# A change to a kernel

A Trainium2 kernel in raw Bass. Each change is traced through the code before it is run; then its result is given, and at the end why.

## The kernel

This version passes the check below. Parts that the changes do not touch are left out, as marked.

~~~python
from contextlib import ExitStack
import numpy as np
import concourse.bass as bass
from concourse import mybir
F32 = mybir.dt.float32
BF16 = mybir.dt.bfloat16
F32R = mybir.dt.float32r
ALU = mybir.AluOpType
ACT = mybir.ActivationFunctionType
AX = mybir.AxisListType
P = 128
D = 256
DC = D // P
T = 1024
KT = T // P
BANK = 512
EPS = 1e-5
FAR = -1e30
def wait(engine, sem, value):
    if not isinstance(value, int) or value > 0:
        engine.wait_ge(sem, value)
def tile_stats(nc, X, STATS, t):
    nc.vector.bn_stats(STATS[:, t, :], X[:, t, :])
def ln_scales(nc, STATS, MEAN, RS, tag, loads=None, consts=None):
    with ExitStack() as ctx:
        VE, DM, SD, R0, R1 = (STATS[:, :, i] for i in (0, 3, 1, 4, 2))
        var_ready = ctx.enter_context(nc.semaphore(f"var_ready_{tag}"))
        sd_ready = ctx.enter_context(nc.semaphore(f"sd_ready_{tag}"))
        with nc.Block() as block:
            if loads is not None:
                @block.sync
                def _(sp):
                    loads(sp)
            if consts is not None:
                @block.gpsimd
                def _(pool):
                    consts(pool)
            @block.vector
            def _(dve):
# ... lines 40 to 46 left out
                dve.drain()
                nc.vector.scalar_tensor_tensor(out=VE, in0=DM, scalar=0.25, in1=VE,
                                               op0=ALU.mult, op1=ALU.add).then_inc(var_ready, 1)
# ... lines 50 to 52 left out
                dve.drain()
                nc.vector.tensor_tensor(R1, R0, R0, ALU.mult)
                dve.drain()
                nc.vector.tensor_tensor(R1, R1, VE, ALU.mult)
                dve.drain()
                nc.vector.tensor_scalar(R1, R1, -0.5, 1.5, ALU.mult, ALU.add)
                dve.drain()
                nc.vector.tensor_tensor(RS[:, :], R0, R1, ALU.mult)
            @block.scalar
# ... lines 62 to 68 stand in the diff
    G = 4
    NPAIR = HH // 2
    PARTS_Q = (0, 0, 1)
# ... lines 72 to 76 left out
    NS = 2 * B
    MAXB = [((4, 0),), ((0, 0), (4, 1)), ((5, 0),), ((1, 0), (5, 1)), ((6, 0),), ((2, 0),), ((7, 0),), ((6, 1),),
            ((3, 0),), ((7, 1),)]
    GROUPS = [(g, c, kt) for g in range(2) for c in range(2) for kt in range(4 * (c + 1))]
    NG = len(GROUPS)
# ... lines 82 to 103 left out
    def pair_load(pair):
        parts = MAXB[pair[0][4]]
        return 0.48 + len(parts) * width(*parts[0]) / BANK
    def step(n):
        pieces = []
# ... lines 109 to 117 left out
        for units, at in ((ahead[:-4], turns), (ahead[-4:], projected), (value_units(n + 1), weighed)):
# ... lines 119 to 132 left out
        units = (maxima(0, 1)[EARLY:] if n == 0 else []) + maxima(n + 1, 0) + maxima(n + 1, 1)
# ... lines 134 to 150 left out
        n, (g, c, _) = i // NG, GROUPS[i % NG]
        return 4 * n + 2 * g + c
    EARLY = 12
# ... lines 154 to 163 left out
    MASKED = [i for i in range(NG * NS) if GROUPS[i % NG][2] // 4 == GROUPS[i % NG][1]]
    with ExitStack() as ctx:
        def sb(name, shape, dt=F32):
            return ctx.enter_context(nc.sbuf_tensor(name, shape, dt))
        def sem(name):
            return ctx.enter_context(nc.semaphore(name))
# ... lines 170 to 174 left out
        XT = sb("xnT", [P, DC, T])
# ... lines 176 to 180 left out
        XN = sb("xn", [P, 2, D])
        M2 = sb("maxima", [P, HH, 2 * KT])
        NM = sb("row_max", [P, 2, G * KT])
# ... lines 184 to 189 stand in the diff
        ST = [ctx.enter_context(nc.psum_tensor(f"scoresT{i}", [P, 2, BANK], F32)) for i in range(2)]
        PV = ctx.enter_context(nc.psum_tensor("pv", [P, BANK], F32))
        stack_d = nc.dram_tensor("stack_scratch", [2, 2, KR, HH, T], F32).ap()
        max_d = nc.dram_tensor("max_scratch", [2, 2, 2, G * KT, P], F32).ap()
        x_in = sem("x0_in")
        later_in = [sem(f"x{b}_in") for b in range(1, B)]
# ... lines 196 to 206 left out
        freed = {False: sem("front_free"), True: sem("front_free_act")}
# ... lines 208 to 225 left out
        def load_batch(queue, b, signal, parts=1):
# ... lines 227 to 230 left out
        block = ctx.enter_context(nc.Block())
# ... lines 232 to 295 left out
        def _(pool):
# ... lines 297 to 312 left out
            pool.wait_ge(values_filled, 1)
            pool.wait_ge(masks_made, 3)
# ... lines 315 to 326 stand in the diff
                if k >= 3:
                    pe.wait_ge(freed[BY_ACT[k - 3]], NFREE[k - 3])
# ... lines 329 to 387 left out
            def scores(i, pr):
# ... lines 389 to 393 left out
                bank = ST[pr]
# ... lines 395 to 423 left out
        def _(act):
# ... lines 425 to 442 left out
            def project(k, n, u):
                at, uses = (4 * n + u) % 3, (4 * n + u) // 3
                wait(act, parts_stored[at], 16 * 3 * uses)
                act.wait_ge(front_done, k + 1)
                nc.scalar.activation(PC[:, at, 0, :], F[k % 3][:, :], ACT.Copy).then_inc(rounded, 1)
            def exponential(i, pr):
                g, c, kt = GROUPS[i % NG]
                at = first_query(c, kt)
                act.wait_ge(scores_ready, 2 * i + pr + 1)
                if pr == 0:
# ... lines 453 to 458 stand in the diff
                    copy_out(phase(i) - 1)
            def deviations(i):
# ... lines 461 to 466 stand in the diff
                for c in range(DC):
                    nc.scalar.activation(turned[:, c], raw[:, c], ACT.Copy).then_inc(weights_turned, 1)
# ... lines 469 to 478 left out
        def _(dve):
            def stats(b):
                dve.wait_ge(later_in[b - 1] if b else x_in, 16 if b else 32)
                for t in range(KT):
                    tile_stats(nc, X, STATS, KT * b + t)
# ... lines 484 to 518 left out
            def norm(b, t):
                at = KT * b + t
                nc.vector.tensor_scalar(XN[:, t % 2, :], X[:, at, :], MEAN[:, at:at + 1], RS[:, at:at + 1],
                                        ALU.subtract, ALU.mult).then_inc(xn_ready, 1)
# ... lines 523 to 534 left out
            def row_max(k, n, g, pr, i, e):
                h = G * g + 2 * pr + e
                w, parts = width(*MAXB[i][0]), len(MAXB[i])
# ... lines 538 to 557 left out
            def add_out(k, ph):
# ... lines 559 to 571 left out
                if (hf, g) == (1, 1):
                    dve.drain()
# ... lines 574 to 576 left out
            for unit in FRONT:
# ... lines 578 to 585 left out
                if unit[0] == "o" and unit[1] % 4 == 0 and unit[1] // 4 in STATS_AT:
                    stats(STATS_AT[unit[1] // 4])
                if unit == ("o", LN_AT):
# ... lines 589 to 614 stand in the diff
                for s, r in PAIRS:
                    ps = bank(n)
                    for c in range(DC):
                        mm = nc.tensor.transpose(ps[:, c * P:(c + 1) * P],
                                                 WQ[:, c, s, 2 * r * KD:2 * (r + 1) * KD], ident[:, :])
                    mm.then_inc(filled, 1)
                    n += 1
                for s, r in PAIRS:
                    nc.tensor.transpose(bank(n)[:, 0:NK],
                                        KY[:, s, 2 * r:2 * (r + 1), :].rearrange("k h n -> k (h n)"),
                                        ident[0:NK, 0:NK]).then_inc(filled, 1)
                    n += 1
                for b in range(NB):
                    ps = bank(n)
# ... lines 629 to 631 left out
                    mm.then_inc(filled, 1)
                    n += 1
                for c in range(DC):
                    ps = bank(n)
                    for i, (s, r) in enumerate(PAIRS):
                        mm = nc.tensor.matmul(ps[:, i * P:(i + 1) * P], WQT[:, s, r, c * P:(c + 1) * P],
                                              KB[:, s, r, :], start=True, stop=True)
                    mm.then_inc(filled, 1)
                    n += 1
            @block.vector
# ... lines 642 to 685 stand in the diff
    NR = NE // NK
    FF = Wg.shape[1]
    FB = FF // P
    TT = 4
    TM = TT * P
    NM = B * KT // TT
    TOPK = 8
    ND = NB + FB
    with ExitStack() as ctx:
        def sb(name, shape, dt=F32):
# ... lines 696 to 712 stand in the diff
        SD = sb("silu_down", [P, NB, TM])
        GS = sb("silu_gate", [P, 2, TM])
        HT = sb("hiddenT", [P, FB, TM])
# ... lines 716 to 723 left out
        sizes = np.cumsum([0, DC * 2 * H * KD, 2 * H * KD, NB * D])
        WQ = early[:, sizes[0]:sizes[1]].rearrange("p (c s n) -> p c s n", c=DC, s=2)
        KY = early[0:NK, sizes[1]:sizes[2]].rearrange("p (s h n) -> p s h n", s=2, h=H)
# ... lines 727 to 732 stand in the diff
                sp.dma_start(WQ[:, c, :, :], Wq[c * P:(c + 1) * P, :].rearrange("p (s n) -> p s n", s=2))\
                  .then_inc(prep_in, 16)
            for s in range(2):
                sp.dma_start(KY[:, s, :, :], keys[:, :, s, :].rearrange("h k n -> k h n")).then_inc(prep_in, 16)
# ... lines 737 to 744 stand in the diff
        ALL_IN = 16 * len(moves)
        weights_in = sem("weights0_in")
        def later_loads(sp):
# ... lines 748 to 760 stand in the diff
        h_done = sem("h_done")
        td_ready = sem("td_ready")
# ... lines 763 to 772 left out
        out_done = sem("out_done")
        out_free = sem("out_free")
# ... lines 775 to 780 stand in the diff
        def ring(m):
            units = []
            for t in range(TT):
                units += [("w", m, t, a) for a in range(2)]
# ... lines 785 to 790 stand in the diff
                pe.wait_ge(xn_ready, TT * m + t + 1)
                for c in range(DC):
# ... lines 793 to 802 stand in the diff
                for e in range(4):
                    mm = nc.tensor.transpose(bank[:, e * P:(e + 1) * P],
                                             S[:, t, (4 * a + e) * P:(4 * a + e + 1) * P], ident[:, :])
                mm.then_inc(st_done, 1)
            def consumed(unit):
                kind, m, t, a = unit
# ... lines 809 to 815 stand in the diff
                    pe.wait_ge(dg_free, ND * (m + 1) - 1 + j)
                else:
                    consumed(units[j - 2])
                kind, n, t, a = units[j]
                if kind == "w":
                    turn_weights(R[j % 2], n, t, a)
                elif kind == "x":
# ... lines 823 to 857 stand in the diff
                else:
                    pe.wait_ge(out_free, TT * m + t - 1)
                for f in range(FB):
# ... lines 861 to 875 left out
                        ring_unit(m, per * t + j)
                    experts_out(m, t)
# ... lines 878 to 884 stand in the diff
                dense(m)
                outputs(m)
        @block.gpsimd
# ... lines 888 to 894 stand in the diff
                            pool.wait_ge(td_ready, m + 1)
                        wait(pool, masked, k - H + 1)
                        nc.gpsimd.tensor_tensor(A[:, h, :].rearrange("p (i j) -> p i j", i=NR),
                                                SM[:, m % 2, t, 0, h, 0:NR].unsqueeze(2).to_broadcast([P, NR, NK]),
                                                SM[:, m % 2, t, 1, h, :].unsqueeze(1).to_broadcast([P, NR, NK]),
                                                ALU.add).then_inc(a_ready, 1)
            def add_bias(m):
                pool.wait_ge(xn_ready, TT * (m + 1))
                xs = X[:, TT * m:TT * (m + 1), :]
                nc.gpsimd.tensor_tensor(xs, xs, bdr[:, :].unsqueeze(1).to_broadcast([P, TT, D]), ALU.add).then_inc(biased, 1)
# ... lines 905 to 910 left out
        @block.scalar
        def _(act):
# ... lines 913 to 926 stand in the diff
                    nc.scalar.activation(SD[:, n, :], R[n % 4][:, :], ACT.Silu).then_inc(dg_free, 1)
                else:
                    f = n - NB
                    wait(act, h_done, FB * m + f - 1)
# ... lines 931 to 935 left out
            def exp_pairs(m, t, h):
                T = TT * m + t
                act.wait_ge(a_ready, H * T + h + 1)
                if h < 2:
                    wait(act, summed, 3 * (T - 1) + h + 2)
                elif h == 2:
                    act.wait_ge(s_begun, T + 1)
                else:
                    act.wait_ge(summed, 3 * T + 1)
                nc.scalar.activation(E[h % 2][:, :], A[:, h, :], ACT.Exp, bias=NMX[:, H * t + h:H * t + h + 1])\
                   .then_inc(e_ready, 1)
                if h == 1:
                    act.wait_ge(masked, H * T + 1)
                    act.wait_ge(rz_ready, m + 1)
                    wait(act, st_done, 2 * (TT * (m - 1) + t + 1))
                    nc.scalar.activation(S[:, t, :], E[0][:, :], ACT.Copy, scale=RZ[:, H * t:H * t + 1])\
                       .then_inc(s_begun, 1)
# ... lines 953 to 963 stand in the diff
            exp_top(0)
            for k in range(TT * H):
                exp_pairs(0, k // H, k % H)
# ... lines 967 to 979 stand in the diff
        def _(dve):
            def norm(m, t):
                if t == 3:
                    dve.wait_ge(front_done, front_at(m, 0, 0))
                elif m:
                    dve.wait_ge(front_done, front_at(m - 1, 0, t or 3))
# ... lines 986 to 994 stand in the diff
            def candidates(m):
                dve.drain()
                shape = [P, TT * H, TOPK, TOPK]
                nc.vector.tensor_tensor(C[:, :, :, :], TOP[:, 0, :, :].unsqueeze(3).to_broadcast(shape),
                                        TOP[:, 1, :, :].unsqueeze(2).to_broadcast(shape), ALU.add)
                dve.drain()
# ... lines 1001 to 1003 left out
            def less_max(m):
                dve.drain()
                nc.vector.tensor_scalar(NMX[:, :], T8[:, :, 0], -1.0, None, ALU.mult)
                nc.vector.tensor_tensor(TD[:, :, :], T8[:, :, :], T8[:, :, 0:1].to_broadcast([P, TT * H, TOPK]), ALU.subtract)
                dve.drain()
                dve.sem_inc(td_ready, 1)
            def hidden(m, f):
                dve.wait_ge(u_done, FB * m + f + 1)
# ... lines 1012 to 1020 left out
            def mask(m, t, h):
                T = TT * m + t
# ... lines 1023 to 1026 left out
            def sum_up(m, t, h):
                T = TT * m + t
# ... lines 1029 to 1033 left out
                nc.vector.scalar_tensor_tensor(out=S[:, t, :], in0=E[h % 2][:, :], scalar=RZ[:, H * t + h:H * t + h + 1],
                                               in1=S[:, t, :], op0=ALU.mult, op1=ALU.add,
                                               accum_out=SUM[:, t:t + 1] if h == H - 1 else None).then_inc(summed, 1)
            def choose_head(m, t, h):
# ... lines 1038 to 1046 stand in the diff
                dve.drain()
                nc.vector.tensor_tensor(S[:, :, NE - 1], S[:, :, NE - 1], SUM[:, :], ALU.add).then_inc(s_ready, 1)
            def weigh(m, t, a):
                dve.wait_ge(st_done, 2 * (TT * m + t) + a + 1)
                dve.wait_ge(dg_free, ND * m + NB)
# ... lines 1052 to 1055 left out
            def add(m, t):
                if t == 0:
                    dve.wait_ge(biased, m + 1)
# ... lines 1059 to 1064 stand in the diff
                    top_sims(m + 1, t)
                for f in range(FB):
                    hidden(m, f)
                    if tops and f == 0:
                        candidates(m + 1)
                    if tops and 0 < f <= TT:
# ... lines 1071 to 1076 stand in the diff
                more = m + 1 < NM
                if more:
                    top_sum(m + 1)
                for t in range(TT):
                    if m or t:
                        weigh(m, t, 0)
                        weigh(m, t, 1)
                    if t:
# ... lines 1085 to 1103 stand in the diff
            less_max(0)
            for t in range(3):
                norm(2, t)
# ... lines 1107 to 1131 left out
def rotary_attention(nc, X, STATS, MEAN, RS, B, Wq, Wk, Wv, Wo, cos_d, sin_d, ident, later):
    HD = Wq.shape[0]
    half = HD // 2
    NT = B * KT
    GROUPS = [(4 * g, 4) for g in range(NT // 4 - 1)] + [(NT - 4, 2), (NT - 2, 1), (NT - 1, 1)]
# ... lines 1137 to 1140 left out
    FRONT_AT = {0: [("x", 0), ("x", 1)], 2: [("k", 0), ("q", 0)], 3: [("v", 0)],
# ... lines 1142 to 1144 left out
    def front_units(n):
        b, t = divmod(n, KT)
        units = [("v", 0, t)] if n < 2 else []
        if b + 1 < B:
            units = units + [(kind, b + 1, i) for kind, i in FRONT_AT.get(t, [])]
# ... lines 1150 to 1162 left out
    with ExitStack() as ctx:
        def sb(name, shape, dt=F32):
            return ctx.enter_context(nc.sbuf_tensor(name, shape, dt))
        def sem(name):
            return ctx.enter_context(nc.semaphore(name))
        RAW = sb("w_raw", [P, 4, D])
# ... lines 1169 to 1173 left out
        XT = sb("xnT1", [P, DC, T])
# ... lines 1175 to 1185 left out
        R = [ctx.enter_context(nc.psum_tensor(f"ring1_{i}", [P, BANK], F32)) for i in range(3)]
# ... lines 1187 to 1220 left out
        block = ctx.enter_context(nc.Block())
# ... lines 1222 to 1233 left out
        def _(sp):
            later.load(sp, W1R)
# ... lines 1236 to 1343 left out
        def _(pool):
            def rotate(kind, b, i):
                n = r_count(kind, b, i)
                tok = slice(i * BANK, (i + 1) * BANK)
                pool.wait_ge(sw_ready, 2 * n)
                nc.gpsimd.tensor_tensor(SW[:, n % 2, :], SW[:, n % 2, :], SIN[:, tok], ALU.mult).then_inc(sin_ready, 1)
                pool.wait_ge(sin_ready, n)
                pool.wait_ge(rc_ready, n)
                nc.gpsimd.tensor_tensor(QK[:, SIDES.index(kind), b % 2, tok], RC[:, n % 2, :], SW[:, n % 2, :], ALU.add)\
                  .then_inc(rope_ready, 1)
            later.clear()
            pool.wait_ge(rot_in, 32)
            for kind, i in FRONT_FIRST:
                if kind in SIDES:
                    rotate(kind, 0, i)
            for n in range(NT):
                for kind, b, i in front_units(n):
                    if kind in SIDES:
                        rotate(kind, b, i)
        @block.scalar
        def _(act):
            def swap(kind, b, i):
                n = r_count(kind, b, i)
                bank = bank_of((kind, b, i))
# ... lines 1368 to 1371 left out
            def exps(n):
                act.wait_ge(max_ready, n + 1)
                wait(act, t_done, 2 * (n - 1))
                nc.scalar.activation(PQ[:, n % 2, :], SC[n % 2][:, :], ACT.Exp, bias=NMX[:, n % 2:n % 2 + 1],
                                     accum_out=ZS[:, n % KT:n % KT + 1]).then_inc(exp_done, 1)
# ... lines 1377 to 1404 left out
        def _(dve):
# ... lines 1406 to 1415 left out
            def norm(b, i):
                wait(dve, x_done, x_count(b, i) - 2)
                for k in range(2):
                    at = KT * b + 2 * i + k
                    op = nc.vector.tensor_scalar(XN[:, i % 2, k, :], X[:, at, :], MEAN[:, at:at + 1], RS[:, at:at + 1],
                                                 ALU.subtract, ALU.mult)
                op.then_inc(xn_ready, 1)
# ... lines 1423 to 1453 left out
            def add(unit):
                _, start, size = unit
                z = slice(start % KT, start % KT + size)
                dve.wait_ge(exp_done, start + size)
                nc.vector.reciprocal(RZ[:, z], ZS[:, z]).then_inc(recip_ready, 1)
                dve.wait_ge(y_done, y_count(start))
                dve.wait_ge(recip_ready, y_count(start))
                for i in range(size):
                    n = start + i
                    nc.vector.scalar_tensor_tensor(out=X[:, n, :], in0=bank_of(unit)[:, i * D:(i + 1) * D],
                                                   scalar=RZ[:, n % KT:n % KT + 1], in1=X[:, n, :],
                                                   op0=ALU.mult, op1=ALU.add).then_inc(x_added, 1)
            def stats(unit):
                _, start, size = unit
                for n in range(start, start + size):
                    dve.wait_ge(x_added, n + 1)
                    tile_stats(nc, X, STATS, n)
# ... lines 1471 to 1494 left out
class MixtureWeights:
    def __init__(self, nc, ctx, Wm, bm, emb, W1, b1, W2, b2, Wo, bo):
        def sb(name, shape, dt=F32):
            return ctx.enter_context(nc.sbuf_tensor(name, shape, dt))
        self.nc = nc
        self.HD, self.E = emb.shape
        self.I = W1.shape[2]
# ... lines 1502 to 1533 left out
    def split(self, dve, raw):
        low = slice(2 * self.HD, 4 * self.HD)
        dve.wait_ge(self.weights_in, self.all_in)
        self.nc.vector.tensor_copy(self.w1s[:, :, :], raw[:, :, :]).then_inc(self.rounded, 1)
        dve.wait_ge(self.rounded, 1)
        self.nc.vector.tensor_tensor(self.w1s[low, :, :], raw[low, :, :], self.w1s[low, :, :].bitcast(F32), ALU.subtract)
def mixture_ffn(nc, X, STATS, MEAN, RS, B, weights, out, ident):
    HD, E, I, G = weights.HD, weights.E, weights.I, weights.G
    HC = D // P
    H = G * HC
    TT = 4
    TM = TT * P
    NM = B * KT // TT
    NU = HC * E
    NP = 2 * NU
    HPB = 3
    GE, GGROUPS = 4, 4
    NG = NU // GE
    with ExitStack() as ctx:
        def sb(name, shape, dt=F32):
            return ctx.enter_context(nc.sbuf_tensor(name, shape, dt))
        def sem(name):
            return ctx.enter_context(nc.semaphore(name))
# ... lines 1557 to 1559 left out
        XT = sb("xnT2", [P, DC, TM])
# ... lines 1561 to 1580 left out
        stored = sem("x_stored")
# ... lines 1582 to 1600 left out
        block = ctx.enter_context(nc.Block())
# ... lines 1602 to 1604 left out
        FRONT_AT = dict(zip((0, 1, 2, 3, 4, 5, 6, 7, 8, 9, 10, 11, 12, 13, 18, 19, 20, 22), FRONT))
# ... lines 1606 to 1750 left out
        def _(pool):
# ... lines 1752 to 1767 left out
            def sum_up(m, par):
                pool.wait_ge(xn_ready, TT * (m + 1))
                xs = X[:, TT * m:TT * (m + 1), :]
# ... lines 1771 to 1808 left out
        def _(dve):
            dve.sem_inc(misc_free, 1)
            dve.sem_inc(y_ready, 1)
            def norm(m, half, _):
                for t in range(2 * half, 2 * half + 2):
                    nc.vector.tensor_scalar(XN[:, t, :], X[:, TT * m + t, :], MEAN[:, TT * m + t:TT * m + t + 1],
                                            RS[:, TT * m + t:TT * m + t + 1], ALU.subtract, ALU.mult).then_inc(xn_ready, 1)
# ... lines 1816 to 1825 left out
            def split(m, h, _):
                dve.drain()
                nc.vector.tensor_tensor(PCH[:, h, 1, :], HX[:, h, :], PCH[:, h, 0, :].bitcast(F32), ALU.subtract)\
                  .then_inc(slices_ready, 1)
# ... lines 1830 to 1906 left out
def make_ident(nc, ident):
    with ExitStack() as ctx:
        zeroed = ctx.enter_context(nc.semaphore("ident_zeroed"))
        made = ctx.enter_context(nc.semaphore("ident_made"))
        with nc.Block() as block:
            @block.gpsimd
            def _(pool):
                nc.gpsimd.memset(ident[:, :], 0.0).then_inc(zeroed, 1)
                pool.wait_ge(zeroed, 1)
                nc.gpsimd.affine_select(out=ident[:, :], in_=ident[:, :], compare_op=ALU.not_equal, fill=1.0,
                                        base=0, pattern=[[-1, P]], channel_multiplier=1).then_inc(made, 1)
                pool.wait_ge(made, 1)
def program(nc, a, out):
    B = a["L0_attn_x"].shape[0]
    NT = B * KT
    with ExitStack() as ctx:
        X = ctx.enter_context(nc.sbuf_tensor("x_tiles", [P, NT, D], F32))
        MEAN = ctx.enter_context(nc.sbuf_tensor("ln_mean", [P, NT], F32))
        RS = ctx.enter_context(nc.sbuf_tensor("ln_rstd", [P, NT], F32))
# ... lines 1926 to 1935 stand in the diff
                         a["rotation_cos"], a["rotation_sin"], ident, later)
        mixture_ffn(nc, X, STATS, MEAN, RS, B, later, out, ident)
_INS = ["L0_attn_x", "L0_attn_Wq", "L0_attn_Wk", "L0_attn_Wv",
# ... lines 1939 to 1944 left out
def kernel(**inputs):
# ... lines 1946 to 1955 left out
    shape = inputs["L0_attn_x"].shape
# ... lines 1957 to 1963 left out
~~~

## The check

Each version is built for the chip and then run in the instruction-level simulator with its race detector on. The run must end, and the outputs must be finite and agree with the reference within bounds. A version can fail by a data race, a semaphore race, a deadlock, NaN or inf, wrong values, a read of memory that it has not written, or a refusal by the build. The simulator fills memory that was never written with NaN and refuses most reads of bytes that still belong to an earlier tile.

## Change 1, to the kernel above

~~~diff
--- before.py
+++ after.py
@@ -62,7 +62,41 @@
             def _(act):
                 act.wait_ge(var_ready, 1)
                 nc.scalar.activation(SD, VE, ACT.Sqrt).then_inc(sd_ready, 1)
-def causal_attention(nc, x, X, STATS, MEAN, RS, B, Wq, Wk, Wv, ident):
+class DenseParts:
+    COLS = 64
+    SLOTS = 6
+    def __init__(self, nc, ctx, Wg, Wu):
+        self.nc = nc
+        self.weights = Wg, Wu
+        self.FB = Wg.shape[1] // P
+        self.DOWN = 8
+        self.UNITS = self.DOWN + 2 * self.FB
+        self.scratch = nc.dram_tensor("dense_scratch", [self.UNITS, P, 2, DC, P], F32).ap()
+        self.pieces = [(i, f, c, h) for i in range(2) for f in range(self.FB) for c in range(DC)
+                       for h in range(P // self.COLS)]
+        self.raw_in = ctx.enter_context(nc.semaphore("dense_raw_in"))
+        self.high_made = ctx.enter_context(nc.semaphore("dense_high_made"))
+        self.low_made = ctx.enter_context(nc.semaphore("dense_low_made"))
+        self.stored = ctx.enter_context(nc.semaphore("dense_stored"))
+        self.down_stored = ctx.enter_context(nc.semaphore("down_stored"))
+    def load_piece(self, pool, raw, k):
+        i, f, c, h = self.pieces[k]
+        wait(pool, self.low_made, k)
+        pool.dma_start(raw[:, :], self.weights[i][c * P:(c + 1) * P, f * P + h * self.COLS:f * P + (h + 1) * self.COLS])\
+            .then_inc(self.raw_in, 16)
+    def high_part(self, act, raw, parts, k):
+        act.wait_ge(self.raw_in, 16 * (k + 1))
+        wait(act, self.stored, 16 * k)
+        self.nc.scalar.activation(parts[:, 0, :], raw[:, :], ACT.Copy).then_inc(self.high_made, 1)
+    def low_part(self, pool, raw, parts, k):
+        i, f, c, h = self.pieces[k]
+        pool.wait_ge(self.high_made, k + 1)
+        self.nc.gpsimd.tensor_tensor(parts[:, 1, :], raw[:, :], parts[:, 0, :].bitcast(F32), ALU.subtract)\
+            .then_inc(self.low_made, 1)
+        pool.wait_ge(self.low_made, k + 1)
+        pool.dma_start(self.scratch[self.DOWN + 2 * f + i, :, :, c, h * self.COLS:(h + 1) * self.COLS],
+                       parts[:, :, :].bitcast(F32)).then_inc(self.stored, 16)
+def causal_attention(nc, x, X, STATS, MEAN, RS, B, Wq, Wk, Wv, ident, dense):
     H, HS = Wq.shape[0], Wq.shape[2]
     HH = H // 2
     HV = HS + 1
@@ -184,6 +218,9 @@
         MP = sb("max_parts", [G * KT, 2, P], F32R)
         OS = sb("outT", [P, 2, BANK])
         RZ = sb("recip_sum", [P, 4, G])
+        RAW = sb("dense_raw", [P, dense.COLS])
+        PARTS = sb("dense_pieces", [P, 2, dense.COLS], F32R)
+        EVERY = len(MASKED) // len(dense.pieces)
         WS = [PT[:, 0, i, :].rearrange("p (c f h d) -> p c f d h", c=DC, f=2, h=HH) for i in range(2)]
         ON = OS[:, :, 0:4 * G * HS].rearrange("p a (t j d) -> p a t j d", t=4, j=G)
         F = [ctx.enter_context(nc.psum_tensor(f"front{i}", [P, BANK], F32)) for i in range(3)]
@@ -315,12 +352,16 @@
             pool.dma_start(MH[64:P, :], MH[0:64, :]).then_inc(halves_copied, 16)
             pool.dma_start(IH[64:P, :, :], IH[0:64, :, :]).then_inc(halves_copied, 16)
             fill_rows(1)
-            for i in MASKED:
+            for k, i in enumerate(MASKED):
                 pool.wait_ge(probs_ready, 2 * i + 2)
                 at = first_query(*GROUPS[i % NG][1:])
                 tile = PT[:, i % NPT, :, at:at + P]
                 nc.gpsimd.affine_select(out=tile, in_=tile, compare_op=ALU.is_ge, fill=0.0, base=0,
                                         pattern=[[0, G], [1, P]], channel_multiplier=-1).then_inc(masked, 1)
+                if k // EVERY < len(dense.pieces) and k % EVERY == 0:
+                    dense.load_piece(pool, RAW, k // EVERY)
+                if k // EVERY < len(dense.pieces) and k % EVERY == EVERY - 1:
+                    dense.low_part(pool, RAW, PARTS, k // EVERY)
         @block.tensor
         def _(pe):
             def bank_free(k):
@@ -453,6 +494,8 @@
                     wait(act, pv_done, i - NPT + 1)
                 nc.scalar.activation(PT[:, i % NPT, 2 * pr:2 * pr + 2, at:BANK], ST[pr][:, :, at:BANK], ACT.Exp,
                                      scale=SCALE).then_inc(probs_ready, 1)
+                if pr == 1 and i in HIGH_AT:
+                    dense.high_part(act, RAW, PARTS, HIGH_AT[i])
                 if pr == 1 and kt == 1 and i >= NG // 6:
                     if phase(i) - 1 == LN_AT + 1:
                         deviations(2)
@@ -461,6 +504,7 @@
                 lo, hi = LN[i]
                 act.wait_ge(var_ready, i + 1)
                 nc.scalar.activation(STATS[:, lo:hi, 1], STATS[:, lo:hi, 0], ACT.Sqrt).then_inc(sd_ready, 1)
+            HIGH_AT = {MASKED[EVERY * k + EVERY - 2]: k for k in range(len(dense.pieces))}
             deviations(0)
             act.wait_ge(weights_in, 16 * 3 * DC)
             for turned, raw in ((wq, WS[0]), (wk, WS[1])):
@@ -589,26 +633,34 @@
                     ln_begin(2)
                 if unit == ("o", LN_AT + 1):
                     ln_end(2)
-def expert_weights(nc, WQ, KY, DN, loaded, MT, DT, WQT, KB, ident, later_loads):
+def expert_weights(nc, WQ, KY, DN, loaded, MT, DP, WQT, KB, ident, later_loads, dense):
     NK, _, H, KD = KY.shape
     NB = DN.shape[1]
     PAIRS = [(p, r) for p in range(2) for r in range(H // 2)]
     NP = len(PAIRS)
+    NC = 2 * NP
+    def copies(n):
+        return n // 2 + 1 if n < NC else NP + n + 1 - NC
     with ExitStack() as ctx:
         PS = [ctx.enter_context(nc.psum_tensor(f"prep{i}", [P, BANK], F32)) for i in range(4)]
         filled = ctx.enter_context(nc.semaphore("prep_filled"))
         copied_dve = ctx.enter_context(nc.semaphore("prep_copied_dve"))
         copied_act = ctx.enter_context(nc.semaphore("prep_copied_act"))
+        high = ctx.enter_context(nc.semaphore("prep_high"))
         zeroed = ctx.enter_context(nc.semaphore("prep_zeroed"))
         with nc.Block() as block:
             @block.sync
             def _(sp):
                 later_loads(sp)
+                for b in range(NB):
+                    sp.wait_ge(copied_dve, copies(NC + b))
+                    sp.dma_start(dense.scratch[b], DP[:, b, :, :, :].bitcast(F32)).then_inc(dense.down_stored, 16)
             @block.tensor
             def _(pe):
                 def bank(n):
                     if n >= 4:
-                        pe.wait_ge(copied_act if n % 2 else copied_dve, (n - 4) // 2 + 1)
+                        odd = n % 2 if n - 4 < NC else 0
+                        pe.wait_ge(copied_act if odd else copied_dve, copies(n - 4))
                     return PS[n % 4]
                 pe.wait_ge(loaded, 16 * (DC + 3))
                 n = 0
@@ -642,44 +694,50 @@
             def _(dve):
                 nc.vector.memset(KB[:, :, :, :], 0.0).then_inc(zeroed, 1)
                 dve.wait_ge(zeroed, 1)
-                for n in range(0, 2 * NP + NB + DC, 2):
+                for n in range(0, NC, 2):
                     dve.wait_ge(filled, n + 1)
                     ps = PS[n % 4]
                     if n < NP:
                         s, r = PAIRS[n]
                         op = nc.vector.tensor_copy(WQT[:, s, r, :], ps[:, 0:D])
-                    elif n < 2 * NP:
+                    else:
                         s, r = PAIRS[n - NP]
                         nc.vector.tensor_copy(KB[0:KD, s, r, 0:NK], ps[0:KD, 0:NK])
                         op = nc.vector.tensor_copy(KB[KD:P, s, r, NK:P], ps[KD:P, 0:NK])
-                    elif n < 2 * NP + NB:
-                        b = n - 2 * NP
-                        op = nc.vector.tensor_copy(DT[:, :, b * P:(b + 1) * P],
-                                                   ps[:, 0:D].rearrange("p (c e) -> p c e", c=DC))
-                    else:
-                        op = nc.vector.tensor_copy(MT[:, n - 2 * NP - NB, :], ps[:, :])
                     op.then_inc(copied_dve, 1)
+                for b in range(NB):
+                    dve.wait_ge(high, b + 1)
+                    ps = PS[(NC + b) % 4]
+                    nc.vector.tensor_tensor(DP[:, b, 1, :, :], ps[:, 0:D].rearrange("p (c e) -> p c e", c=DC),
+                                            DP[:, b, 0, :, :].bitcast(F32), ALU.subtract).then_inc(copied_dve, 1)
+                for c in range(DC):
+                    dve.wait_ge(high, NB + c + 1)
+                    ps = PS[(NC + NB + c) % 4]
+                    nc.vector.tensor_tensor(MT[:, 1, c, :], ps[:, :], MT[:, 0, c, :].bitcast(F32), ALU.subtract)\
+                      .then_inc(copied_dve, 1)
             @block.scalar
             def _(act):
                 act.wait_ge(zeroed, 1)
-                for n in range(1, 2 * NP + NB + DC, 2):
+                for n in range(1, NC, 2):
                     act.wait_ge(filled, n + 1)
                     ps = PS[n % 4]
                     if n < NP:
                         s, r = PAIRS[n]
                         op = nc.scalar.activation(WQT[:, s, r, :], ps[:, 0:D], ACT.Copy)
-                    elif n < 2 * NP:
+                    else:
                         s, r = PAIRS[n - NP]
                         nc.scalar.activation(KB[0:KD, s, r, 0:NK], ps[0:KD, 0:NK], ACT.Copy)
                         op = nc.scalar.activation(KB[KD:P, s, r, NK:P], ps[KD:P, 0:NK], ACT.Copy)
-                    elif n < 2 * NP + NB:
-                        b = n - 2 * NP
-                        op = nc.scalar.activation(DT[:, :, b * P:(b + 1) * P],
-                                                  ps[:, 0:D].rearrange("p (c e) -> p c e", c=DC), ACT.Copy)
-                    else:
-                        op = nc.scalar.activation(MT[:, n - 2 * NP - NB, :], ps[:, :], ACT.Copy)
                     op.then_inc(copied_act, 1)
-def expert_ffn(nc, X, STATS, MEAN, RS, B, Wg, bg, Wu, bu, Wd, bd, Wq, keys, down, up, ident):
+                for b in range(NB):
+                    act.wait_ge(filled, NC + b + 1)
+                    ps = PS[(NC + b) % 4]
+                    nc.scalar.activation(DP[:, b, 0, :, :], ps[:, 0:D].rearrange("p (c e) -> p c e", c=DC), ACT.Copy)\
+                      .then_inc(high, 1)
+                for c in range(DC):
+                    act.wait_ge(filled, NC + NB + c + 1)
+                    nc.scalar.activation(MT[:, 0, c, :], PS[(NC + NB + c) % 4][:, :], ACT.Copy).then_inc(high, 1)
+def expert_ffn(nc, X, STATS, MEAN, RS, B, Wg, bg, Wu, bu, Wd, bd, Wq, keys, down, up, ident, dense_w):
     H, NK, _, KD = keys.shape
     NE = down.shape[0]
     NB = NE // P
@@ -696,17 +754,15 @@
             return ctx.enter_context(nc.sbuf_tensor(name, shape, dt))
         def sem(name):
             return ctx.enter_context(nc.semaphore(name))
-        MT = sb("sim_weights", [P, DC, 2 * H * NK])
-        DT = sb("downT", [P, DC, NE])
+        MT = sb("sim_weights", [P, 2, DC, 2 * H * NK], F32R)
+        DW = sb("dense_weights", [P, dense_w.SLOTS, 2, DC, P], F32R)
         UP = sb("up_sb", [P, NB, D])
-        wg = sb("wg_sb", [P, DC, FF])
-        wu = sb("wu_sb", [P, DC, FF])
         wd = sb("wd_sb", [P, FB, D])
         bgc = sb("bg_col", [P, FB])
         buc = sb("bu_col", [P, FB])
         bdr = sb("bd_rows", [P, D])
         XN = sb("xn0", [P, 3, D])
-        XT = sb("xnT0", [P, 2, DC, TM])
+        XT = sb("xnT0", [P, 2, 2, DC, TM], F32R)
         SM = sb("sims", [P, 2, TT, 2, H, NK])
         A = sb("pair_sums", [P, H, NE])
         S = sb("expert_weight", [P, TT, NE])
@@ -727,6 +783,7 @@
         DN = early[:, sizes[2]:sizes[3]].rearrange("p (b d) -> p b d", b=NB)
         WQT = early2[:, 0:H * D].rearrange("p (s r d) -> p s r d", s=2, r=H // 2)
         KB = early2[:, H * D:H * (D + P)].rearrange("p (s r k) -> p s r k", s=2, r=H // 2)
+        DP = SD[:, :, :].rearrange("p b (s c e) -> p b s c e", s=2, c=DC).bitcast(F32R)
         prep_in = sem("prep_in")
         def loads(sp):
             for c in range(DC):
@@ -737,8 +794,6 @@
             sp.dma_start(DN[:, :, :], down.rearrange("(b p) d -> p b d", p=P)).then_inc(prep_in, 16)
         moves = [(bgc[:, :], bg.rearrange("(b p) -> p b", p=P)),
                  (buc[:, :], bu.rearrange("(b p) -> p b", p=P)),
-                 (wg[:, :, :], Wg.rearrange("(c p) f -> p c f", p=P)),
-                 (wu[:, :, :], Wu.rearrange("(c p) f -> p c f", p=P)),
                  (wd[:, :, :], Wd.rearrange("(b p) d -> p b d", p=P)),
                  (UP[:, :, :], up.rearrange("(b p) d -> p b d", p=P)),
                  (bdr[:, :], bd.rearrange("(a d) -> a d", a=1).to_broadcast([P, D]))]
@@ -748,13 +803,16 @@
             for dst, src in moves:
                 sp.dma_start(dst, src, allow_slow_non_contiguous=True).then_inc(weights_in, 16)
         ln_scales(nc, STATS, MEAN, RS, "f0", loads)
-        expert_weights(nc, WQ, KY, DN, prep_in, MT, DT, WQT, KB, ident, later_loads)
+        expert_weights(nc, WQ, KY, DN, prep_in, MT, DP, WQT, KB, ident, later_loads, dense_w)
         R = [ctx.enter_context(nc.psum_tensor(f"dense{i}", [P, BANK], F32)) for i in range(4)]
         E = [ctx.enter_context(nc.psum_tensor(f"pair_exp{i}", [P, NE], F32)) for i in range(2)]
         biased = sem("biased")
         xn_ready = sem("xn0_ready")
         front_done = sem("front0_done")
-        front_free = sem("front0_free")
+        x_high = sem("x0_high")
+        x_split = sem("x0_split")
+        sims_copied = sem("sims_copied")
+        slot_in = [sem(f"dense_slot_in{i}") for i in range(dense_w.SLOTS)]
         dg_done = sem("dg_done")
         dg_free = sem("dg_free")
         u_done = sem("u_done")
@@ -775,6 +833,8 @@
         block = ctx.enter_context(nc.Block())
         def front_at(m, kind, t):
             return 2 * TT * m + TT * kind + t + 1
+        PARTS = ((0, 0), (0, 1), (1, 0))
+        SLOTS, UNITS = dense_w.SLOTS, dense_w.UNITS
         SILUS_AFTER = {3: range(0, 4), 5: range(4, NB)}
         SILUS_AFTER.update({8 + f: range(NB + f, NB + f + 2) for f in range(0, FB, 2)})
         HIDDEN_AFTER = {8 + f: range(f, f + 2) for f in range(0, FB, 2)}
@@ -785,6 +845,26 @@
                 if m + 2 < NM:
                     units += [("xs"[t // 2], m + 2, 2 * (t % 2) + i, 0) for i in range(2)]
             return units
+        @block.sync
+        def _(sp):
+            def product_done(u):
+                m, n = divmod(u, UNITS)
+                f, is_up = divmod(n - NB, 2)
+                if n < NB:
+                    sp.wait_ge(dg_done, ND * m + n + 1)
+                elif is_up:
+                    sp.wait_ge(u_done, FB * m + f + 1)
+                else:
+                    sp.wait_ge(dg_done, ND * m + NB + f + 1)
+            for u in range(UNITS * NM):
+                if u == 0:
+                    sp.wait_ge(dense_w.down_stored, 16 * NB)
+                if u == NB:
+                    sp.wait_ge(dense_w.stored, 16 * len(dense_w.pieces))
+                if u >= SLOTS:
+                    product_done(u - SLOTS)
+                sp.dma_start(DW[:, u % SLOTS, :, :, :].bitcast(F32), dense_w.scratch[u % UNITS])\
+                  .then_inc(slot_in[u % SLOTS], 16)
         @block.tensor
         def _(pe):
             def turn_xn(bank, m, t):
@@ -793,10 +873,11 @@
                     mm = nc.tensor.transpose(bank[:, c * P:(c + 1) * P], XN[:, t % 3, c * P:(c + 1) * P], ident[:, :])
                 mm.then_inc(front_done, 1)
             def similarities(bank, m, t):
-                pe.wait_ge(front_free, front_at(m, 0, t))
+                pe.wait_ge(x_split, TT * m + t + 1)
                 for c in range(DC):
-                    mm = nc.tensor.matmul(bank[:, :], XT[:, m % 2, c, t * P:(t + 1) * P], MT[:, c, :],
-                                          start=(c == 0), stop=(c == DC - 1))
+                    for i, (a, b) in enumerate(PARTS):
+                        mm = nc.tensor.matmul(bank[:, :], XT[:, m % 2, b, c, t * P:(t + 1) * P], MT[:, a, c, :],
+                                              start=(c + i == 0), stop=(c == DC - 1 and i == 2))
                 mm.then_inc(front_done, 1)
             def turn_weights(bank, m, t, a):
                 pe.wait_ge(s_ready, m + 1)
@@ -809,7 +890,7 @@
                 if kind == "w":
                     pe.wait_ge(w_ready, 2 * (TT * m + t) + a + 1)
                 else:
-                    pe.wait_ge(front_free, front_at(m, "xs".index(kind), t))
+                    pe.wait_ge(x_split if kind == "x" else sims_copied, TT * m + t + 1)
             def ring_unit(m, j):
                 units = ring(m)
                 if j < 2:
@@ -823,35 +904,34 @@
                     turn_xn(R[j % 2], n, t)
                 else:
                     similarities(R[j % 2], n, t)
+            def dense_unit(bank, m, n):
+                u = UNITS * m + n
+                pe.wait_ge(slot_in[u % SLOTS], 16 * (u // SLOTS + 1))
+                for c in range(DC):
+                    for i, (a, b) in enumerate(PARTS):
+                        mm = nc.tensor.matmul(bank[:, :], DW[:, u % SLOTS, a, c, :], XT[:, m % 2, b, c, :],
+                                              start=(c + i == 0), stop=(c == DC - 1 and i == 2))
+                return mm
             def dense(m):
-                pe.wait_ge(front_free, front_at(m, 0, TT - 1))
+                pe.wait_ge(x_split, TT * (m + 1))
                 for e in range(NB):
                     if e < 2 and m == 0:
-                        pe.wait_ge(front_free, front_at(1, 1, 2 + e))
+                        pe.wait_ge(sims_copied, TT + 2 + e + 1)
                     elif e < 2:
                         consumed(ring(m - 1)[-2 + e])
                     elif e < 4:
                         wait(pe, out_free, TT * (m - 1) + e + 1)
                     else:
                         pe.wait_ge(dg_free, ND * m + e - 3)
-                    for c in range(DC):
-                        mm = nc.tensor.matmul(R[e % 4][:, :], DT[:, c, e * P:(e + 1) * P], XT[:, m % 2, c, :],
-                                              start=(c == 0), stop=(c == DC - 1))
-                    mm.then_inc(dg_done, 1)
+                    dense_unit(R[e % 4], m, e).then_inc(dg_done, 1)
                 for f in range(FB):
                     pe.wait_ge(dg_free, ND * m + (5 + f if f < 2 else NB + f - 1))
-                    for c in range(DC):
-                        mm = nc.tensor.matmul(R[f % 2][:, :], wg[:, c, f * P:(f + 1) * P], XT[:, m % 2, c, :],
-                                              start=(c == 0), stop=(c == DC - 1))
-                    mm.then_inc(dg_done, 1)
+                    dense_unit(R[f % 2], m, NB + 2 * f).then_inc(dg_done, 1)
                     if f < 2:
                         pe.wait_ge(dg_free, ND * m + 7 + f)
                     else:
                         pe.wait_ge(h_done, FB * m + f - 1)
-                    for c in range(DC):
-                        mm = nc.tensor.matmul(R[2 + f % 2][:, :], wu[:, c, f * P:(f + 1) * P], XT[:, m % 2, c, :],
-                                              start=(c == 0), stop=(c == DC - 1))
-                    mm.then_inc(u_done, 1)
+                    dense_unit(R[2 + f % 2], m, NB + 2 * f + 1).then_inc(u_done, 1)
             def mlp_out(m, t):
                 if t < 2:
                     pe.wait_ge(h_done, FB * (m + 1))
@@ -878,7 +958,8 @@
             for k in range(4 * TT):
                 m, kind, t = k // (2 * TT), k // TT % 2, k % TT
                 if k >= 2:
-                    pe.wait_ge(front_free, k - 1)
+                    was = (k - 2) // (2 * TT), (k - 2) // TT % 2, (k - 2) % TT
+                    pe.wait_ge(sims_copied if was[1] else x_split, TT * was[0] + was[2] + 1)
                 (turn_xn, similarities)[kind](R[k % 2], m, t)
             pe.wait_ge(weights_in, ALL_IN)
             for m in range(NM):
@@ -888,7 +969,7 @@
         def _(pool):
             def pair_sums(m):
                 for t in range(TT):
-                    pool.wait_ge(front_free, front_at(m, 1, t))
+                    pool.wait_ge(sims_copied, TT * m + t + 1)
                     for h in range(H):
                         k = H * (TT * m + t) + h
                         if (t, h) == (0, H - 2):
@@ -913,14 +994,14 @@
             def copy_front(bank, m, kind, t):
                 act.wait_ge(front_done, front_at(m, kind, t))
                 if kind == 0:
-                    nc.scalar.activation(XT[:, m % 2, :, t * P:(t + 1) * P],
+                    nc.scalar.activation(XT[:, m % 2, 0, :, t * P:(t + 1) * P],
                                          bank[:, 0:D].rearrange("p (c t) -> p c t", c=DC), ACT.Copy)\
-                      .then_inc(front_free, 1)
+                      .then_inc(x_high, 1)
                 else:
                     if m >= 2:
                         act.wait_ge(a_ready, H * TT * (m - 1))
                         act.wait_ge(td_ready, m - 1)
-                    nc.scalar.activation(SM[:, m % 2, t, :, :, :], bank[:, :], ACT.Copy).then_inc(front_free, 1)
+                    nc.scalar.activation(SM[:, m % 2, t, :, :, :], bank[:, :], ACT.Copy).then_inc(sims_copied, 1)
             def silu(m, n):
                 act.wait_ge(dg_done, ND * m + n + 1)
                 if n < NB:
@@ -953,11 +1034,10 @@
             def exp_top(m):
                 act.wait_ge(td_ready, m + 1)
                 nc.scalar.activation(TD[:, :, :], TD[:, :, :], ACT.Exp).then_inc(e8_ready, 1)
-            def exps(m, t):
-                if t == 0:
-                    exp_top(m)
-                for h in range(H):
-                    exp_pairs(m, t, h)
+            def copies(m, kind, t):
+                for j, (k, n, tile, _) in enumerate(ring(m)):
+                    if k == kind and j // 4 == t:
+                        copy_front(R[j % 2], n, "xs".index(kind), tile)
             for k in range(4 * TT):
                 copy_front(R[k % 2], k // (2 * TT), k // TT % 2, k % TT)
             act.wait_ge(weights_in, ALL_IN)
@@ -967,13 +1047,14 @@
                 for n in SILUS_AFTER.get(k, ()):
                     silu(0, n)
             for m in range(NM):
-                units = ring(m)
                 for t in range(TT):
-                    if m + 1 < NM:
-                        exps(m + 1, t)
-                    for j, (kind, n, tile, _) in enumerate(units):
-                        if kind != "w" and j // 4 == t:
-                            copy_front(R[j % 2], n, "xs".index(kind), tile)
+                    if m + 1 < NM and t == 0:
+                        exp_top(m + 1)
+                    for h in range(H) if m + 1 < NM else ():
+                        if h == H - 1:
+                            copies(m, "x", t)
+                        exp_pairs(m + 1, t, h)
+                    copies(m, "s", t)
                 if m + 1 < NM:
                     silus(m + 1)
         @block.vector
@@ -986,9 +1067,14 @@
                 at = TT * m + t
                 nc.vector.tensor_scalar(XN[:, t % 3, :], X[:, at, :], MEAN[:, at:at + 1], RS[:, at:at + 1],
                                         ALU.subtract, ALU.mult).then_inc(xn_ready, 1)
+            def split(bank, m, t):
+                dve.wait_ge(x_high, TT * m + t + 1)
+                x = XT[:, m % 2, :, :, t * P:(t + 1) * P]
+                nc.vector.tensor_tensor(x[:, 1], bank[:, 0:D].rearrange("p (c t) -> p c t", c=DC), x[:, 0].bitcast(F32),
+                                        ALU.subtract).then_inc(x_split, 1)
             def top_sims(m, t):
                 wait(dve, masked, H * TT * m)
-                dve.wait_ge(front_free, front_at(m, 1, t))
+                dve.wait_ge(sims_copied, TT * m + t + 1)
                 for s in range(2):
                     for h in range(H):
                         nc.vector.max(TOP[:, s, H * t + h, :], SM[:, m % 2, t, s, h, :])
@@ -1038,9 +1124,6 @@
                 mask(m, t, h)
                 if h:
                     sum_up(m, t, h)
-            def choose(m, t):
-                for h in range(H):
-                    choose_head(m, t, h)
             def rest_to_last(m):
                 dve.drain()
                 nc.vector.tensor_scalar(SUM[:, :], SUM[:, :], -1.0, float(H), ALU.mult, ALU.add)
@@ -1059,6 +1142,10 @@
                 dve.wait_ge(out_done, TT * m + t + 1)
                 nc.vector.tensor_tensor(X[:, TT * m + t, :], X[:, TT * m + t, :], R[2 + t % 2][:, 0:D], ALU.add)\
                   .then_inc(out_free, 1)
+            def stats(m):
+                dve.drain()
+                for t in range(TT):
+                    tile_stats(nc, X, STATS, TT * m + t)
             def first_half(m):
                 tops = m + 1 < NM
                 for t in range(TT) if tops else ():
@@ -1071,6 +1158,8 @@
                         top_pairs(m + 1, f - 1)
                     if tops and f == TT:
                         less_max(m + 1)
+                    if f == FB - 4:
+                        stats(m - 1)
                     if m + 2 < NM and f >= FB - 3:
                         norm(m + 2, f - (FB - 3))
             def second_half(m):
@@ -1085,19 +1174,31 @@
                         add(m, t - 1)
                     if t == 1 and m + 2 < NM:
                         norm(m + 2, 3)
-                    if more:
-                        choose(m + 1, t)
+                    for h in range(H) if more else ():
+                        choose_head(m + 1, t, h)
+                        if h == H - 2 and t < 2 and m + 2 < NM:
+                            split(R[0], m + 2, 2 * t)
+                            split(R[1], m + 2, 2 * t + 1)
+                        if h == H - 2 and t == TT - 1:
+                            add(m, t)
                 if more:
                     rest_to_last(m + 1)
-                add(m, TT - 1)
-                dve.drain()
-                for t in range(TT):
-                    tile_stats(nc, X, STATS, TT * m + t)
-            for m in range(2):
-                for t in range(TT):
-                    norm(m, t)
+                else:
+                    add(m, TT - 1)
+                    stats(m)
+            for t in range(3):
+                norm(0, t)
+            for t in range(TT):
+                split(R[t % 2], 0, t)
+                if t == 0:
+                    norm(0, 3)
+            for t in range(3):
+                norm(1, t)
             for t in range(TT):
                 top_sims(0, t)
+            norm(1, 3)
+            for t in range(TT):
+                split(R[t % 2], 1, t)
             candidates(0)
             for t in range(TT):
                 top_pairs(0, t)
@@ -1926,10 +2027,11 @@
         STATS = ctx.enter_context(nc.sbuf_tensor("ln_stats", [P, NT, 6], F32))
         ident = ctx.enter_context(nc.sbuf_tensor("ident", [P, P], F32))
         make_ident(nc, ident)
+        dense = DenseParts(nc, ctx, a["L0_ffn_Wg"], a["L0_ffn_Wu"])
         causal_attention(nc, a["L0_attn_x"], X, STATS, MEAN, RS, B, a["L0_attn_Wq"], a["L0_attn_Wk"],
-                         a["L0_attn_Wv"], ident)
+                         a["L0_attn_Wv"], ident, dense)
         expert_ffn(nc, X, STATS, MEAN, RS, B, *(a["L0_ffn_" + n] for n in (
-            "Wg", "bg", "Wu", "bu", "Wd", "bd", "Wq", "keys", "down_embed", "up_embed")), ident)
+            "Wg", "bg", "Wu", "bu", "Wd", "bd", "Wq", "keys", "down_embed", "up_embed")), ident, dense)
         later = MixtureWeights(nc, ctx, *(a["L1_ffn_" + n] for n in (
             "Wm", "bm", "expert_emb", "W1", "b1", "W2", "b2", "Wo", "bo")))
         rotary_attention(nc, X, STATS, MEAN, RS, B, *(a["L1_attn_" + n] for n in ("wq", "wk", "wv", "wo")),
~~~

### Trace

1. Hunks in order.
- `DenseParts`: DRAM `dense_scratch`, five semaphores, a load / high / low / store chain per 64-column piece.
- Attention: SBUF `RAW` (256 B) and `PARTS` (512 B), `EVERY`, pool calls in the mask loop, act call through `HIGH_AT`.
- `expert_weights`: `DP` in place of `DT`, two-part `MT`, `copies(n)`, semaphore `high`, stores from sp.
- `expert_ffn`: `DT`, `wg`, `wu` go; `DW` with 6 slots; `XT`, `MT` in F32R pairs; `front_free` becomes `x_high`, `x_split`, `sims_copied`; sync feeder; `dense_unit`; new act and DVE orders; `stats` moved.
- `program`: `dense` passed along.

2. Sizes. `2*H*NK` fills a bank and `KB` holds two NK blocks in 128 columns, so NK=64, H=4, NP=4, NC=8; NB=8, NE=1024. SBUF per partition in the expert stage: `MT` +4 KiB, `DW` +12, `XT` +8, against `DT` -8 and `wg`, `wu` -8 each at FB=8: net 0. Attention grows by 768 B; its total cannot be formed.

3. Does the piece chain close on itself? Piece 0: load with no wait, `raw_in` 16, act waits 16, writes `PARTS[:,0]`, `high_made` 1; pool waits 1, writes `PARTS[:,1]`, `low_made` 1, pool waits 1, stores. Piece 1: load waits `low_made` 1, so both readers of `RAW` are done; act waits `raw_in` 32 and `stored` 16. Pool's next low write follows `high_made` 2, hence `stored` 16. The store's high half is covered by `high_made`. Shapes: `[P,2,64]` on both sides. All data waits hold.

4. Can act and pool block each other? If FB=8 and B=4, pieces number 64, MASKED 128, EVERY 2. `HIGH_AT[MASKED[0]]=0`: act issues `probs_ready` 2 for i=0, pr=1, then waits `raw_in` 16. Pool masks i=0 after `probs_ready` 2, then loads: no cycle. Piece 1: act at MASKED[2] waits `stored` 16, issued after MASKED[1], whose probabilities precede. Last piece: k=126 loads, k=127 does the low part. Pool must first pass `values_filled`, `masks_made` and `fill_rows(1)`; those producers are left out. B and FB are not printed either, so EVERY>=2 rests on unseen shapes.

5. Who waits for the last piece's store before `PARTS` is reused? It is issued after the last mask in use, and the only explicit full wait on `dense_w.stored` is sp's, at `u == NB` of the expert block. The Trainium skill's DMA page gives the completion semaphore as the ordering, so the end of a compute instruction does not cover it. `PARTS` lies after `RZ` among the attention tensors. If a tensor at those bytes is written in `ln_scales` or `expert_weights`, no explicit semaphore wait for the store stands before that write. `HT` and `GS`, high in the expert allocation, are written only after gate products, which follow the full `stored` wait; tensors such as `MT`, `DW`, `XT`, `SM` lie lower. The placement is in left-out lines. This stays a possible race, not a shown one.

6. `expert_weights` counts. PE n=9 waits `copied_act` copies(5)=3: act has copied 1, 3, 5. n=11 waits 4, all act copies. n=12 waits `copied_dve` copies(8)=5: DVE made four even copies and then b=0. n=16 waits copies(12)=9; `KB` and `WQT` are complete by then. Store b waits 4+b+1, after both halves, since DVE waited `high` b+1. PE cannot refill a bank before DVE has subtracted, and that follows act's read. Each DVE subtraction has one PSUM input.

7. `DP` aliases `SD`. Does silu overwrite it during the store? sp waits `down_stored` 128 before u=0; `slot_in[0]`, `dg_done` and then `silu` follow from that. Closed by that line.

8. Slots. u=0..5 go without a product wait; u=6 waits product 0, `dg_done` 1. u=8 (gate f=0) waits `stored` fully and product 2. In the second m at FB=8, u=24 uses slot 0 and PE waits 16*5=80, the fifth load of slot 0 (0, 6, 12, 18, 24). Gate target ND*m+NB+f+1 and up target FB*m+f+1 match the increments. Each slot has its own semaphore, with no second load in flight. Last u is covered by the same formula.

9. Opening run. norm(0,0..2), then split(0,0) after `x_high` 1; PE k=2 waits `x_split` 1. norm(0,3) waits `front_done` 1; k=3 waits `x_split` 2. norm(1,0) waits `front_done` 4, reachable since k=3 is fed. top_sims(0,3) needs `sims_copied` 4; k=7 waits 2. norm(1,3) waits 9, k=8. split(1,t) reads R[t%2], matching k=8..11. k=12 waits `x_split` 5 and 7; k=15 waits 8 and `sims_copied` 6. No cycle.

10. Steady ring at m=1, t=0: units w, w, x0, x1. PE j=2 waits w0 consumed; DVE weighed both before choosing. Act runs heads 0..2, copies x0 and x1, then head 3; DVE splits after head 2. Units j=4,5 wait `x_split` for those tiles. exp_pairs at the next t waits the transposes j=4,5, which now depend on splits already issued. At t=1, norm(m+2,3) precedes the splits and feeds tile 3. At t=3 units j=12,13 wait sims copied at t=2. The early add(m,3) waits `out_done`, whose PE work needs the weights from weigh(m,3,·) and the earlier out_free. The exact PE interleaving of outputs is left out; the printed waits show no ring.

11. XT reuse: turn_xn(m+2) comes after dense(m) on PE, and matmuls complete in program order, so act's write after `front_done` is safe; DVE writes the low half after `x_high`. PSUM: `x_split` means both act and DVE are done with the bank. `start` holds only at c=i=0 and `stop` only at c=1, i=2.

12. Statistics: m-1 is done at f=FB-4 in first_half(m), after its four adds and a drain; the last m goes through the else arm. The explicit norm(2,t) before the loop indicates that m=0 does not use first_half. Products high·high, high·low and low·high match the index pairs and drop only low·low.

13. Ranking. No certain fault is shown. The riskiest new access seems to be the final `PARTS` store; if those bytes are reused only late, the wait at `u == NB` closes it. Within the stage, `wait(act, self.stored, 16 * k)` closes reuse. The forecast is a pass, with a data race as the main alternative.

Verdict before the run: it passes the check (chance of passing: 66 in 100).

### Result

The version passed the check. It also gave the right result on a Trainium2 chip.

## Why change 1 passed

A near version failed with a data race:

~~~text
PsumBankConflict: PSUM bank conflict (core 0): DVE READ(prep0) and the earlier PE WRITE(prep0) both use PSUM bank 0, partitions 0-31, and nothing orders them: the earlier instruction is PE instruction #7465 and engine DVE is only synchronized with PE instructions through #7458.
Prior Instruction I-18602 :  PE Matmult wait:S[prep_copied_dve]>=0 out=[dt.float32@prep0_set:[[512, 128], [1, 64]]] in=[dt.float32@ident_set:[[128, 64], [1, 64]], dt.float32@hiddenT_set+1024:[[4096, 64], [1, 128]]] start_tensor_calc=True stop_tensor_calc=True is_transpose=True tile_size=(64, 128) tile_position=(0, 0)  update:S[prep_filled]++1
[cut]
~~~

From that version to this one:

~~~diff
--- before.py
+++ after.py
@@ -640,6 +640,6 @@
     NP = len(PAIRS)
     NC = 2 * NP
-    def copies(n, odd):
-        return (n - odd + 1) // 2 if n < NC else NP + (0 if odd else n + 1 - NC)
+    def copies(n):
+        return n // 2 + 1 if n < NC else NP + n + 1 - NC
     with ExitStack() as ctx:
         PS = [ctx.enter_context(nc.psum_tensor(f"prep{i}", [P, BANK], F32)) for i in range(4)]
@@ -654,5 +654,5 @@
                 later_loads(sp)
                 for b in range(NB):
-                    sp.wait_ge(copied_dve, copies(NC + b, 0))
+                    sp.wait_ge(copied_dve, copies(NC + b))
                     sp.dma_start(dense.scratch[b], DP[:, b, :, :, :].bitcast(F32)).then_inc(dense.down_stored, 16)
             @block.tensor
@@ -661,5 +661,5 @@
                     if n >= 4:
                         odd = n % 2 if n - 4 < NC else 0
-                        pe.wait_ge(copied_act if odd else copied_dve, copies(n - 4, odd))
+                        pe.wait_ge(copied_act if odd else copied_dve, copies(n - 4))
                     return PS[n % 4]
                 pe.wait_ge(loaded, 16 * (DC + 3))
~~~

The easiest place to break is the reuse of the four `PS` banks in `expert_weights`. Bank n is refilled by PE once `bank(n)` has waited for the copy of fill n-4. With `n // 2 + 1`, n=4 waits `copied_dve` >= 1 and n=5 waits `copied_act` >= 1, so DVE has copied fill 0 and act fill 1. At the seam, `NP + n + 1 - NC` gives 5 for n=12: four even copies and the subtraction for b=0, which itself follows act's read through `high`.

The near version used `(n - odd + 1) // 2`. For fill 0 it gives 0, and for fill 1 also 0: one too few for every n below NC. From NC on it gave the same values as now. The message prints `wait:S[prep_copied_dve]>=0` on a 64-row transpose into `prep0`, which is the KY transpose at n=4. DVE's read of fill 0 was synchronized only through #7458. With two transposes in each of the four WQ fills, #7465 is the first KY transpose and #7458 ends fill 0.

The rule comes from the message and the PSUM skill page: two engines on one bank and quadrant must be ordered.

The trace in hindsight. The forecast was right. Step 6 decided the tied place, with correct counts at n=9, 11, 12 and 16, but it skipped n=4, which the message reports, and n=5, where the near version's target was 0 as well.

Step 5 is false in "`HT` and `GS`, high in the expert allocation, are written only after gate products": the message reads KY from `hiddenT_set+1024`, and `loads` fills KY before any product.

Steps 4 and 5 rested on left-out shapes and placement. The message's stride 4096 with TM=512 gives FB=8. Step 5's reuse doubt is settled for this simulated version. Step 7 did not ask whether `early2`, whose placement is left out, shares bytes with `DP`; the pass answers that too, for the simulator.

To carry over. When a change rewrites the function that turns a bank's fill number into a semaphore target, evaluate it at the first reuse (here n=4 and n=5) and at each seam; a target of 0 is no wait.
